# A change to a kernel

A Trainium2 kernel in Tile for eight cores. Each change is traced through the code before it is run; then its result is given, and at the end why.

## The inputs

From the reference program:

~~~python
kernel_name = 'mk_xattn_ffn_d1_seqx_r2_276421'
~~~

The reference program's inputs, by name, type and shape, before any split over the cores:

~~~text
x: bfloat16 [8, 1024, 512]
ctx_1024: bfloat16 [8, 1024, 512]
L0_xattn_Wq: bfloat16 [512, 512]
L0_xattn_bq: bfloat16 [512]
L0_xattn_Wk: bfloat16 [512, 512]
L0_xattn_bk: bfloat16 [512]
L0_xattn_Wv: bfloat16 [512, 512]
L0_xattn_bv: bfloat16 [512]
L0_xattn_Wo: bfloat16 [512, 512]
L0_xattn_bo: bfloat16 [512]
L0_ffn_expert_sel: bfloat16 [16, 512]
L0_ffn_keys: bfloat16 [16, 512, 128]
L0_ffn_values: bfloat16 [16, 128, 512]
L0_ffn_route_scale: bfloat16 [1]
~~~

## The kernel

This version passes the check below.

~~~python
import contextlib
import math
from concourse import bass, mybir
from concourse.libnrt import (PhysicalAddress, get_dma_mask_from_physical, logical_to_physical_core_id)
BF = mybir.dt.bfloat16
F32 = mybir.dt.float32
ALU = mybir.AluOpType
ACTF = mybir.ActivationFunctionType
ENG = mybir.EngineType
def input_shard_spec():
    b = ("core_a", "core_b", "hbm")
    return {"x": (b, None, None), "ctx_1024": (b, None, None)}
def kernel(tc, ins, outs):
    nc = tc.nc
    out = outs[0]
    pid = nc.sync.partition_id()
    NB, NH, HD = 8, 16, 32
    SC = 1.0 / math.sqrt(HD)
    xv = ins["x"][0].rearrange("(b p) d -> p b d", p=128)
    cv = ins["ctx_1024"][0].rearrange("(b p) d -> p b d", p=128)
    wv = {n: ins["L0_xattn_W" + n].rearrange("(c p) m -> p c m", p=128) for n in "qkvo"}
    keysv = ins["L0_ffn_keys"].rearrange("e (c p) h -> p e c h", p=128)
    valsv = ins["L0_ffn_values"].rearrange("e p d -> p e d")
    stage = [nc.dram_tensor(f"stage{c}", [7, 128, 512], BF) for c in range(NB)]
    gdr = [nc.dram_tensor(f"gdr{c}", [16, 256], BF) for c in range(4)]
    with contextlib.ExitStack() as es:
        cst = es.enter_context(tc.sbuf_pool(name="cst", bufs=1))
        wk = es.enter_context(tc.sbuf_pool(name="wk", bufs=2))
        fes = es.enter_context(contextlib.ExitStack())
        pool = {"p": fes.enter_context(tc.psum_pool(name="pf", bufs=1)), "n": 6}
        def k4(shape, name):
            return wk.tile(shape, BF, name=name, tag="k4", bufs=10)
        XT = cst.tile([128, NB, 512], BF, name="XT")
        xt = [XT[:, i, :] for i in range(NB)]
        xb = [cst.tile([128, 512], F32, name=f"xb{i}") for i in range(NB)]
        ctx = [k4([128, 4, 512], f"ctx{i}") for i in range(2)]
        W = {n: k4([128, 4, 512], f"W{n}") for n in "kqv"}
        W["o"] = cst.tile([128, 4, 512], BF, name="Wo")
        keys = cst.tile([128, 16, 4, 128], BF, name="keys")
        vals = cst.tile([128, 16, 512], BF, name="vals")
        brow = cst.tile([8, 128], BF, name="brow")
        bo_bc = cst.tile([128, 512], BF, name="bo_bc")
        bv_bc = cst.tile([128, 512], BF, name="bv_bc")
        rs_bf = cst.tile([128, 1], BF, name="rs_bf")
        sel = cst.tile([16, 512], BF, name="sel")
        es.enter_context(tc.manual_schedule(engines={ENG.PE, ENG.Activation, ENG.DVE, ENG.Pool, ENG.SP}))
        for q in range(2):
            nc.sync.dma_start(out=ctx[0][:, 2 * q:2 * q + 2], in_=cv[:, 2 * q:2 * q + 2, :])
        nc.scalar.dma_start(out=W["k"][:], in_=wv["k"])
        nc.sync.dma_start(out=XT[:, 0:4], in_=xv[:, 0:4, :])
        nc.scalar.dma_start(out=W["q"][:], in_=wv["q"])
        ident = cst.tile([128, 128], BF, name="ident")
        nc.gpsimd.memset(ident[:], 1.0)
        nc.gpsimd.affine_select(out=ident[:], in_=ident[:], pattern=[[-1, 128]], compare_op=ALU.is_equal, fill=0.0, base=0, channel_multiplier=1)
        nhalf = cst.tile([128, 1], F32, name="nhalf")
        nc.gpsimd.memset(nhalf[:], -0.5)
        for k, n in enumerate("qk"):
            nc.gpsimd.dma_start(out=brow[4 * k:4 * k + 4, :], in_=ins["L0_xattn_b" + n].rearrange("(c p) -> c p", p=128))
        nc.sync.dma_start(out=ctx[1][:], in_=cv[:, 4:8, :])
        nc.sync.dma_start(out=XT[:, 4:8], in_=xv[:, 4:8, :])
        nc.sync.dma_start(out=W["v"][:], in_=wv["v"])
        nc.gpsimd.dma_start(out=bv_bc[:], in_=ins["L0_xattn_bv"][:].partition_broadcast(128))
        nc.gpsimd.dma_start(out=sel[:], in_=ins["L0_ffn_expert_sel"][:, :])
        nc.gpsimd.dma_start(out=bo_bc[:], in_=ins["L0_xattn_bo"][:].partition_broadcast(128))
        nc.gpsimd.dma_start(out=rs_bf[:], in_=ins["L0_ffn_route_scale"][:].partition_broadcast(128))
        nc.sync.dma_start(out=W["o"][:], in_=wv["o"])
        for q in range(2):
            nc.sync.dma_start(out=keys[:, 8 * q:8 * q + 8], in_=keysv[:, 8 * q:8 * q + 8])
        for q in range(2):
            nc.sync.dma_start(out=vals[:, 8 * q:8 * q + 8], in_=valsv[:, 8 * q:8 * q + 8])
        def fp(shape, dt=F32, name="f"):
            return pool["p"].tile(shape, dt, name=name, tag="F", bufs=pool["n"])
        def ap_(shape, dt=F32, name="a"):
            return pool["p"].tile(shape, dt, name=name, tag="A", bufs=1)
        Vt = [cst.tile([128, NH, HD + 1], BF, name=f"V{j}") for j in range(NB)]
        for j in range(NB):
            nc.gpsimd.memset(Vt[j][:, :, HD:HD + 1], 1.0)
        QT = [cst.tile([128, 1024], BF, name=f"QT{m}") for m in range(4)]
        KT = [cst.tile([128, 1024], BF, name=f"KT{m}") for m in range(4)]
        def ln_stats(src):
            st = wk.tile([128, 6], F32, name="st", bufs=4)
            nc.vector.bn_stats(out=st[:], in_=src)
            mv = wk.tile([128, 2], F32, name="mv", bufs=4)
            nc.vector.bn_aggr(out=mv[:], in_=st[:])
            rstd = wk.tile([128, 1], F32, name="rstd", bufs=4)
            nc.vector.tensor_scalar(out=rstd[:], in0=mv[:, 1:2], scalar1=1e-5, scalar2=None, op0=ALU.add)
            nc.gpsimd.tensor_tensor(out=rstd[:], in0=rstd[:], in1=nhalf[:], op=ALU.pow)
            return mv, rstd
        def ln_apply(dst, src, mv, rstd):
            nc.vector.tensor_scalar(out=dst, in0=src, scalar1=mv[:, 0:1], scalar2=rstd[:], op0=ALU.subtract, op1=ALU.mult)
        def transp4(pt, src):
            for c in range(4):
                nc.tensor.transpose(pt[:, c, :], src[:, 128 * c:128 * c + 128], ident[:])
        bT = cst.tile([128, 8], F32, name="bT")
        def unit_tr(dst, src, eng):
            pt = fp([128, 4, 128], BF, "pt")
            transp4(pt, src)
            if eng == "a":
                return lambda: nc.scalar.copy(out=dst, in_=pt[:])
            return lambda: nc.vector.tensor_copy(out=dst, in_=pt[:])
        def unit_kq(T, w, bcol, src, m, hf, eng):
            p = fp([128, 512])
            for c in range(4):
                nc.tensor.matmul(p[:], W[w][:, c, 128 * m:128 * m + 128], src[:, c, :], start=(c == 0), stop=(c == 3))
            dst = T[m][:, 512 * hf:512 * hf + 512]
            if eng == "a":
                return lambda: nc.scalar.activation(out=dst, in_=p[:], func=ACTF.Identity, bias=bT[:, bcol + m:bcol + m + 1])
            return lambda: nc.vector.tensor_scalar(out=dst, in0=p[:], scalar1=bT[:, bcol + m:bcol + m + 1], scalar2=None, op0=ALU.add)
        def unit_v(cT, j):
            b = j % 4
            p = fp([128, 512])
            for c in range(4):
                nc.tensor.matmul(p[:], cT[:, c, 128 * b:128 * b + 128], W["v"][:, c, :], start=(c == 0), stop=(c == 3))
            return lambda: nc.vector.tensor_tensor(out=Vt[j][:, :, 0:HD], in0=p[:].rearrange("p (h d) -> p h d", d=HD), in1=bv_bc[:].rearrange("p (h d) -> p h d", d=HD), op=ALU.add)
        queue = []
        pend = []
        later = []
        def flush():
            while pend:
                pend.pop(0)()
        def F(n=1):
            for _ in range(n):
                if queue:
                    ev = queue.pop(0)()
                    ls = list(later)
                    later.clear()
                    flush()
                    for f in ls:
                        f()
                    pend.append(ev) if ev is not None else None
                else:
                    flush()
        cT = [None, None]
        xT = [None, None]
        mvr = {}
        for i in range(4):
            mvr[i] = ln_stats(xt[i])
        def xn_of(i):
            xn = wk.tile([128, 512], BF, name="xn", bufs=3)
            ln_apply(xn[:], xt[i], *mvr[i])
            return xn
        cT[0] = k4([128, 4, 512], "cT")
        xT[0] = k4([128, 4, 512], "xT")
        for b in range(4):
            queue.append(lambda b=b: unit_tr(cT[0][:, :, 128 * b:128 * b + 128], ctx[0][:, b, :], "a"))
        F(4)
        pb = ap_([128, 8], BF, "pb")
        nc.tensor.transpose(pb[:], brow[:], ident[0:8, 0:8])
        flush()
        nc.vector.tensor_copy(out=bT[:], in_=pb[:])
        for m in range(4):
            queue.append(lambda m=m: unit_kq(KT, "k", 4, cT[0], m, 0, "a"))
        for b in range(4):
            queue.append(lambda b=b: unit_tr(xT[0][:, :, 128 * b:128 * b + 128], xn_of(b), "v"))
        F(8)
        flush()
        cT[1] = k4([128, 4, 512], "cT")
        xT[1] = k4([128, 4, 512], "xT")
        for m in range(4):
            queue.append(lambda m=m: unit_kq(QT, "q", 0, xT[0], m, 0, "a"))
            queue.append(lambda b=m: unit_tr(cT[1][:, :, 128 * b:128 * b + 128], ctx[1][:, b, :], "a"))
        for i in range(4, 8):
            mvr[i] = ln_stats(xt[i])
        F(8)
        for b in range(4):
            queue.append(lambda b=b: unit_tr(xT[1][:, :, 128 * b:128 * b + 128], xn_of(4 + b), "v"))
        F(4)
        flush()
        psel = ap_([128, 4, 16], BF, "psel")
        for c in range(4):
            nc.tensor.transpose(psel[:, c, :], sel[:, 128 * c:128 * c + 128], ident[0:16, 0:16])
        selT = cst.tile([128, 4, 16], BF, name="selT")
        nc.vector.tensor_copy(out=selT[:], in_=psel[:])
        rs = cst.tile([128, 1], F32, name="rs")
        nc.vector.tensor_copy(out=rs[:], in_=rs_bf[:])
        fes.close()
        ps = es.enter_context(tc.psum_pool(name="ps", bufs=1))
        pool["p"], pool["n"] = ps, 2
        def add_xb(i):
            nc.gpsimd.tensor_tensor(out=xb[i][:], in0=xt[i], in1=bo_bc[:], op=ALU.add)
        for i in range(3):
            add_xb(i)
        def qv(j):
            queue.append(lambda: unit_v(cT[j // 4], j))
        def qk2(T, w, bc, src, m):
            queue.append(lambda: unit_kq(T, w, bc, src, m, 1, "v"))
        qv(0), qv(1)
        for m in range(4):
            qk2(QT, "q", 0, xT[1], m)
        qv(2)
        for m in range(4):
            qk2(KT, "k", 4, cT[1], m)
        for j in range(3, 8):
            qv(j)
        PT = {}
        def scores(j, g):
            if not 0 <= j < NB:
                return
            lo = 128 if j == 0 else 0
            hi = 256 if j == NB - 1 else 384
            q0 = 128 * (j - 1)
            s = ps.tile([128, 4, 512], F32, name="s", tag="S", bufs=1)
            for i in range(4):
                nc.tensor.matmul(s[:, i, lo:hi], KT[g][32 * i:32 * i + 32, 128 * j:128 * j + 128],
                                 QT[g][32 * i:32 * i + 32, q0 + lo:q0 + hi], start=True, stop=True,
                                 tile_position=(32 * i, 0))
            pt = wk.tile([128, 4, 384], BF, name="PT", bufs=15)
            nc.scalar.activation(out=pt[:, :, lo:hi], in_=s[:, :, lo:hi], func=ACTF.Exp, scale=SC)
            if j > 0:
                nc.gpsimd.affine_select(out=pt[:, :, 0:128], in_=pt[:, :, 0:128], pattern=[[0, 4], [1, 128]], compare_op=ALU.is_ge, fill=0.0, base=0, channel_multiplier=-1)
            if j < NB - 1:
                nc.gpsimd.affine_select(out=pt[:, :, 256:384], in_=pt[:, :, 256:384], pattern=[[0, 4], [-1, 128]], compare_op=ALU.is_ge, fill=0.0, base=0, channel_multiplier=1)
            PT[j, g] = pt
        st = {}
        def ok(b):
            return 0 <= b < NB
        def pv(b, h2):
            js = [j for j in (b - 1, b, b + 1) if ok(j)]
            o = ps.tile([128, 8, HD + 1], F32, name="o", tag="O", bufs=1)
            for k in range(8):
                h = 8 * h2 + k
                for j in js:
                    sl = 128 * (b - j + 1)
                    nc.tensor.matmul(o[:, k, :], PT[j, h // 4][:, h % 4, sl:sl + 128], Vt[j][:, h, :], start=(j == js[0]), stop=(j == js[-1]))
            st["o"] = o
        def norm(b, h2):
            o = st["o"]
            if h2 == 0:
                st["ao"] = wk.tile([128, 512], BF, name="ao", bufs=2)
            rc = wk.tile([128, 8, 1], F32, name="rc", bufs=2)
            nc.vector.reciprocal(out=rc[:], in_=o[:, :, HD:HD + 1])
            nc.vector.tensor_tensor(out=st["ao"][:, 256 * h2:256 * h2 + 256].rearrange("p (h d) -> p h d", d=HD), in0=o[:, :, 0:HD], in1=rc[:].to_broadcast([128, 8, HD]), op=ALU.mult)
        x2T = {}
        gT = {}
        gbc = {}
        def router(b, lg):
            ls = wk.tile([128, 16], F32, name="ls", bufs=2)
            nc.vector.tensor_copy(out=ls[:], in_=lg[:])
            ex = wk.tile([128, 16], F32, name="ex", bufs=2)
            nc.scalar.activation(out=ex[:], in_=lg[:], func=ACTF.Exp, scale=-1.0)
            m8 = wk.tile([128, 8], F32, name="m8", bufs=2)
            nc.vector.max(out=m8[:], in_=ls[:])
            nc.vector.tensor_scalar(out=ex[:], in0=ex[:], scalar1=1.0, scalar2=None, op0=ALU.add)
            sg = wk.tile([128, 16], F32, name="sg", bufs=2)
            nc.vector.reciprocal(out=sg[:], in_=ex[:])
            gs = wk.tile([128, 16], F32, name="gs", bufs=2)
            sm = wk.tile([128, 1], F32, name="sm", bufs=2)
            nc.vector.scalar_tensor_tensor(out=gs[:], in0=ls[:], scalar=m8[:, 3:4], in1=sg[:], op0=ALU.is_ge, op1=ALU.mult, accum_out=sm[:])
            rr = wk.tile([128, 1], F32, name="rr", bufs=2)
            nc.vector.tensor_scalar(out=rr[:], in0=sm[:], scalar1=1e-9, scalar2=None, op0=ALU.max)
            nc.vector.reciprocal(out=rr[:], in_=rr[:])
            gb = wk.tile([128, 16], BF, name="gb", bufs=2)
            nc.vector.tensor_scalar(out=gb[:], in0=gs[:], scalar1=rr[:], scalar2=rs[:], op0=ALU.mult, op1=ALU.mult)
            return gb
        cc = es.enter_context(tc.collective(replica_groups=[list(range(8))], shared_outs=[s[:] for s in stage], sems=NB))
        def send(c):
            for arm in tc.SwitchCoreId([ENG.Pool], n=128):
                lg = arm.logical
                r = lg % 8
                dst = logical_to_physical_core_id(lg - r, arm.node_id_4, trn_type="TRN2")
                me = arm.pa.phys
                if r != 0:
                    mask = get_dma_mask_from_physical(me, dst)
                    pa = PhysicalAddress.from_phys(dst)
                    cc.remote_dma(stage[c][r - 1], xt[c], remote_sem=cc.sems[c], pid=pa.pnc, routing_id=pa.rid, dma_engine_mask=mask)
                else:
                    cc.wait_entry_barrier(synchronizes=[stage[c][:]])
                    n = sum(bin(get_dma_mask_from_physical(logical_to_physical_core_id(lg + q, arm.node_id_4, trn_type="TRN2"), me)).count("1") for q in range(1, 8))
                    cc.wait_inc(cc.sems[c], n, acquire=[stage[c][:]])
        def store(cs):
            with tc.If(pid == 0):
                for c in cs:
                    nc.sync.dma_start(out=out[0, 128 * c:128 * c + 128, :], in_=xt[c])
                    nc.sync.dma_start(out=out[1:8, 128 * c:128 * c + 128, :], in_=stage[c][:])
        stores = []
        sent = {}
        def flush_stores(s):
            ready = [c for c in stores if sent.setdefault(c, s) < s]
            if ready:
                store(ready)
                for c in ready:
                    stores.remove(c)
        def queue_ffn(c):
            hT = [None, None]
            def f1(k):
                if k % 4 == 0:
                    hT[k // 4] = k4([128, 8, 256], "hT")
                p = fp([128, 2, 256])
                for u in range(2):
                    for cc_ in range(4):
                        nc.tensor.matmul(p[:, u, :], keys[:, 2 * k + u, cc_, :], x2T[c][:, cc_, :], start=(cc_ == 0), stop=(cc_ == 3))
                kk = 2 * (k % 4)
                h = hT[k // 4]
                g = gbc[c][k // 4]
                return lambda: nc.vector.scalar_tensor_tensor(out=h[:, kk:kk + 2, :], in0=p[:], scalar=0.0, in1=g[:, kk:kk + 2, :], op0=ALU.max, op1=ALU.mult)
            hold = {}
            def f2(b, k):
                i = 2 * c + b
                if k == 0:
                    hold[b] = fp([128, 512])
                p = hold[b]
                for e in range(4 * k, 4 * k + 4):
                    nc.tensor.matmul(p[:], hT[e // 8][:, e % 8, 128 * b:128 * b + 128], vals[:, e, :], start=(e == 0), stop=(e == 15))
                if k < 3:
                    return None
                def ev():
                    nc.vector.tensor_tensor(out=xt[i], in0=p[:], in1=xb[i][:], op=ALU.add)
                    later.append(lambda: send(i))
                    stores.append(i)
                return ev
            for k in range(8):
                queue.append(lambda k=k: f1(k))
            for b in range(2):
                for k in range(4):
                    queue.append(lambda b=b, k=k: f2(b, k))
        def slot(s, nf):
            b = s - 2
            a = s - 3
            flush()
            scores(s, 0)
            if ok(b):
                pv(b, 0)
            if ok(a):
                xn = wk.tile([128, 512], BF, name="xn", bufs=3)
                ln_apply(xn[:], xb[a][:], *st.pop("ln"))
                c = a // 2
                if a % 2 == 0:
                    x2T[c] = wk.tile([128, 4, 256], BF, name="x2T", bufs=3)
                    gT[c] = wk.tile([16, 256], BF, name="gT", bufs=2)
            F(nf[0])
            if ok(b):
                norm(b, 0)
            scores(s, 1)
            if ok(b):
                pv(b, 1)
            if ok(a):
                pt = ap_([128, 4, 128], BF, "pt")
                transp4(pt, xn)
            F(nf[1])
            if ok(a):
                nc.vector.tensor_copy(out=x2T[c][:, :, 128 * (a % 2):128 * (a % 2) + 128], in_=pt[:])
            if ok(b):
                norm(b, 1)
            scores(s, 2)
            if ok(a):
                lg = ap_([128, 16], F32, "lg")
                for cc_ in range(4):
                    nc.tensor.matmul(lg[:], x2T[c][:, cc_, 128 * (a % 2):128 * (a % 2) + 128], selT[:, cc_, :], start=(cc_ == 0), stop=(cc_ == 3))
            F(nf[2])
            if ok(a):
                gb = router(a, lg)
            if ok(b):
                pt = ap_([128, 4, 128], BF, "pt")
                transp4(pt, st["ao"])
                aoT = wk.tile([128, 4, 128], BF, name="aoT", bufs=2)
                nc.scalar.copy(out=aoT[:], in_=pt[:])
            scores(s, 3)
            F(nf[3])
            if ok(a):
                pg = ap_([16, 128], BF, "pg")
                nc.tensor.transpose(pg[:], gb[:], ident[:])
                nc.vector.tensor_copy(out=gT[c][:, 128 * (a % 2):128 * (a % 2) + 128], in_=pg[:])
                if a % 2 == 1:
                    nc.sync.dma_start(out=gdr[c][:], in_=gT[c][:])
                    gbc[c] = []
                    for q in range(2):
                        t = k4([128, 8, 256], "gbc")
                        nc.sync.dma_start(out=t[:], in_=gdr[c][8 * q:8 * q + 8, :].partition_broadcast(128))
                        gbc[c].append(t)
                    queue_ffn(c)
            if ok(b):
                p = ap_([128, 512])
                for cc_ in range(4):
                    nc.tensor.matmul(p[:], aoT[:, cc_, :], W["o"][:, cc_, :], start=(cc_ == 0), stop=(cc_ == 3))
            F(nf[4])
            if ok(b):
                nc.vector.tensor_tensor(out=xb[b][:], in0=p[:], in1=xb[b][:], op=ALU.add)
                st["ln"] = ln_stats(xb[b][:])
        for s in range(NB + 3):
            if s < 3:
                slot(s, [1, 1, 1, 1, 0])
            elif s < 5:
                slot(s, [1, 1, 0, 0, 0])
            else:
                slot(s, [1, 2, 2, 2, 1])
            if s in (1, 2, 3, 4, 5):
                add_xb(s + 2)
            flush_stores(s)
        k = 0
        while queue:
            F(1)
            k += 1
            if k % 4 == 0:
                flush_stores(100 + k)
        flush()
        for f in later:
            f()
        for c in list(stores):
            store([c])
~~~

## The check

Each version is built for the chip and then run in the instruction-level simulator with its race detector on. The run must end, and the outputs must be finite and agree with the reference within bounds. A version can fail by a data race, a semaphore race, a deadlock, NaN or inf, wrong values, a read of memory that it has not written, or a refusal by the build. The simulator fills memory that was never written with NaN and refuses most reads of bytes that still belong to an earlier tile. Tile gives a tile its slot at its first write; tiles of one tag take their slots in the order in which the code first writes them, while other ready work may be reordered; a deadlock over slots is found when the kernel is built.

## Change 1, to the kernel above

~~~diff
--- before.py
+++ after.py
@@ -29,11 +29,11 @@
         fes = es.enter_context(contextlib.ExitStack())
         pool = {"p": fes.enter_context(tc.psum_pool(name="pf", bufs=1)), "n": 6}
         def k4(shape, name):
-            return wk.tile(shape, BF, name=name, tag="k4", bufs=10)
+            return wk.tile(shape, BF, name=name, tag="k4", bufs=9)
         XT = cst.tile([128, NB, 512], BF, name="XT")
         xt = [XT[:, i, :] for i in range(NB)]
         xb = [cst.tile([128, 512], F32, name=f"xb{i}") for i in range(NB)]
-        ctx = [k4([128, 4, 512], f"ctx{i}") for i in range(2)]
+        ctxt = [k4([128, 4, 512], f"ctx{i}") for i in range(2)]
         W = {n: k4([128, 4, 512], f"W{n}") for n in "kqv"}
         W["o"] = cst.tile([128, 4, 512], BF, name="Wo")
         keys = cst.tile([128, 16, 4, 128], BF, name="keys")
@@ -44,10 +44,9 @@
         rs_bf = cst.tile([128, 1], BF, name="rs_bf")
         sel = cst.tile([16, 512], BF, name="sel")
         es.enter_context(tc.manual_schedule(engines={ENG.PE, ENG.Activation, ENG.DVE, ENG.Pool, ENG.SP}))
-        for q in range(2):
-            nc.sync.dma_start(out=ctx[0][:, 2 * q:2 * q + 2], in_=cv[:, 2 * q:2 * q + 2, :])
+        nc.sync.dma_start(out=ctxt[0][:, 0:2], in_=cv[:, 0:2, :])
         nc.scalar.dma_start(out=W["k"][:], in_=wv["k"])
-        nc.sync.dma_start(out=XT[:, 0:4], in_=xv[:, 0:4, :])
+        nc.sync.dma_start(out=XT[:, 0:2], in_=xv[:, 0:2, :])
         nc.scalar.dma_start(out=W["q"][:], in_=wv["q"])
         ident = cst.tile([128, 128], BF, name="ident")
         nc.gpsimd.memset(ident[:], 1.0)
@@ -56,14 +55,16 @@
         nc.gpsimd.memset(nhalf[:], -0.5)
         for k, n in enumerate("qk"):
             nc.gpsimd.dma_start(out=brow[4 * k:4 * k + 4, :], in_=ins["L0_xattn_b" + n].rearrange("(c p) -> c p", p=128))
-        nc.sync.dma_start(out=ctx[1][:], in_=cv[:, 4:8, :])
+        nc.sync.dma_start(out=XT[:, 2:4], in_=xv[:, 2:4, :])
+        nc.sync.dma_start(out=ctxt[0][:, 2:4], in_=cv[:, 2:4, :])
+        nc.sync.dma_start(out=W["v"][:], in_=wv["v"])
         nc.sync.dma_start(out=XT[:, 4:8], in_=xv[:, 4:8, :])
-        nc.sync.dma_start(out=W["v"][:], in_=wv["v"])
         nc.gpsimd.dma_start(out=bv_bc[:], in_=ins["L0_xattn_bv"][:].partition_broadcast(128))
+        nc.gpsimd.dma_start(out=bo_bc[:], in_=ins["L0_xattn_bo"][:].partition_broadcast(128))
         nc.gpsimd.dma_start(out=sel[:], in_=ins["L0_ffn_expert_sel"][:, :])
-        nc.gpsimd.dma_start(out=bo_bc[:], in_=ins["L0_xattn_bo"][:].partition_broadcast(128))
         nc.gpsimd.dma_start(out=rs_bf[:], in_=ins["L0_ffn_route_scale"][:].partition_broadcast(128))
         nc.sync.dma_start(out=W["o"][:], in_=wv["o"])
+        nc.sync.dma_start(out=ctxt[1][:], in_=cv[:, 4:8, :])
         for q in range(2):
             nc.sync.dma_start(out=keys[:, 8 * q:8 * q + 8], in_=keysv[:, 8 * q:8 * q + 8])
         for q in range(2):
@@ -78,11 +79,11 @@
         QT = [cst.tile([128, 1024], BF, name=f"QT{m}") for m in range(4)]
         KT = [cst.tile([128, 1024], BF, name=f"KT{m}") for m in range(4)]
         def ln_stats(src):
-            st = wk.tile([128, 6], F32, name="st", bufs=4)
+            st = wk.tile([128, 6], F32, name="st", bufs=8)
             nc.vector.bn_stats(out=st[:], in_=src)
-            mv = wk.tile([128, 2], F32, name="mv", bufs=4)
+            mv = wk.tile([128, 2], F32, name="mv", bufs=8)
             nc.vector.bn_aggr(out=mv[:], in_=st[:])
-            rstd = wk.tile([128, 1], F32, name="rstd", bufs=4)
+            rstd = wk.tile([128, 1], F32, name="rstd", bufs=8)
             nc.vector.tensor_scalar(out=rstd[:], in0=mv[:, 1:2], scalar1=1e-5, scalar2=None, op0=ALU.add)
             nc.gpsimd.tensor_tensor(out=rstd[:], in0=rstd[:], in1=nhalf[:], op=ALU.pow)
             return mv, rstd
@@ -98,16 +99,23 @@
             if eng == "a":
                 return lambda: nc.scalar.copy(out=dst, in_=pt[:])
             return lambda: nc.vector.tensor_copy(out=dst, in_=pt[:])
-        def unit_kq(T, w, bcol, src, m, hf, eng):
-            p = fp([128, 512])
-            for c in range(4):
-                nc.tensor.matmul(p[:], W[w][:, c, 128 * m:128 * m + 128], src[:, c, :], start=(c == 0), stop=(c == 3))
-            dst = T[m][:, 512 * hf:512 * hf + 512]
-            if eng == "a":
-                return lambda: nc.scalar.activation(out=dst, in_=p[:], func=ACTF.Identity, bias=bT[:, bcol + m:bcol + m + 1])
-            return lambda: nc.vector.tensor_scalar(out=dst, in0=p[:], scalar1=bT[:, bcol + m:bcol + m + 1], scalar2=None, op0=ALU.add)
-        def unit_v(cT, j):
-            b = j % 4
+        def unit_kq(T, w, bcol, src, q, m2, eng):
+            p = fp([128, 2, 256])
+            for u in range(2):
+                m = 2 * m2 + u
+                for c in range(4):
+                    nc.tensor.matmul(p[:, u, :], W[w][:, c, 128 * m:128 * m + 128], src[:, c, :], start=(c == 0), stop=(c == 3))
+            def ev():
+                for u in range(2):
+                    m = 2 * m2 + u
+                    dst = T[m][:, 256 * q:256 * q + 256]
+                    if eng == "a":
+                        nc.scalar.activation(out=dst, in_=p[:, u, :], func=ACTF.Identity, bias=bT[:, bcol + m:bcol + m + 1])
+                    else:
+                        nc.vector.tensor_scalar(out=dst, in0=p[:, u, :], scalar1=bT[:, bcol + m:bcol + m + 1], scalar2=None, op0=ALU.add)
+            return ev
+        def unit_v(j):
+            cT, b = cTq[j // 2], j % 2
             p = fp([128, 512])
             for c in range(4):
                 nc.tensor.matmul(p[:], cT[:, c, 128 * b:128 * b + 128], W["v"][:, c, :], start=(c == 0), stop=(c == 3))
@@ -121,7 +129,10 @@
         def F(n=1):
             for _ in range(n):
                 if queue:
-                    ev = queue.pop(0)()
+                    fn, dl = queue.pop(0)
+                    if dl < 99:
+                        flush()
+                    ev = fn()
                     ls = list(later)
                     later.clear()
                     flush()
@@ -130,68 +141,81 @@
                     pend.append(ev) if ev is not None else None
                 else:
                     flush()
-        cT = [None, None]
-        xT = [None, None]
+        cTq = {}
+        xTq = {}
         mvr = {}
-        for i in range(4):
-            mvr[i] = ln_stats(xt[i])
         def xn_of(i):
             xn = wk.tile([128, 512], BF, name="xn", bufs=3)
             ln_apply(xn[:], xt[i], *mvr[i])
             return xn
-        cT[0] = k4([128, 4, 512], "cT")
-        xT[0] = k4([128, 4, 512], "xT")
-        for b in range(4):
-            queue.append(lambda b=b: unit_tr(cT[0][:, :, 128 * b:128 * b + 128], ctx[0][:, b, :], "a"))
-        F(4)
+        def tr_c(i, eng):
+            if i % 2 == 0:
+                cTq[i // 2] = wk.tile([128, 4, 256], BF, name="cT", bufs=3)
+            return unit_tr(cTq[i // 2][:, :, 128 * (i % 2):128 * (i % 2) + 128], ctxt[i // 4][:, i % 4, :], eng)
+        def tr_x(i, eng):
+            if i % 2 == 0:
+                xTq[i // 2] = wk.tile([128, 4, 256], BF, name="xT", bufs=2)
+            return unit_tr(xTq[i // 2][:, :, 128 * (i % 2):128 * (i % 2) + 128], xn_of(i), eng)
+        def put(fn, dl=99):
+            queue.append((fn, dl))
+        for i in range(4):
+            mvr[i] = ln_stats(xt[i])
+        for i in range(2):
+            put(lambda i=i: tr_c(i, "a"))
+        F(2)
         pb = ap_([128, 8], BF, "pb")
         nc.tensor.transpose(pb[:], brow[:], ident[0:8, 0:8])
         flush()
         nc.vector.tensor_copy(out=bT[:], in_=pb[:])
-        for m in range(4):
-            queue.append(lambda m=m: unit_kq(KT, "k", 4, cT[0], m, 0, "a"))
-        for b in range(4):
-            queue.append(lambda b=b: unit_tr(xT[0][:, :, 128 * b:128 * b + 128], xn_of(b), "v"))
-        F(8)
-        flush()
-        cT[1] = k4([128, 4, 512], "cT")
-        xT[1] = k4([128, 4, 512], "xT")
-        for m in range(4):
-            queue.append(lambda m=m: unit_kq(QT, "q", 0, xT[0], m, 0, "a"))
-            queue.append(lambda b=m: unit_tr(cT[1][:, :, 128 * b:128 * b + 128], ctx[1][:, b, :], "a"))
-        for i in range(4, 8):
-            mvr[i] = ln_stats(xt[i])
-        F(8)
-        for b in range(4):
-            queue.append(lambda b=b: unit_tr(xT[1][:, :, 128 * b:128 * b + 128], xn_of(4 + b), "v"))
+        for m in range(2):
+            put(lambda m=m: unit_kq(KT, "k", 4, cTq[0], 0, m, "a"))
+        for i in range(2):
+            put(lambda i=i: tr_x(i, "v"))
         F(4)
         flush()
-        psel = ap_([128, 4, 16], BF, "psel")
-        for c in range(4):
-            nc.tensor.transpose(psel[:, c, :], sel[:, 128 * c:128 * c + 128], ident[0:16, 0:16])
-        selT = cst.tile([128, 4, 16], BF, name="selT")
-        nc.vector.tensor_copy(out=selT[:], in_=psel[:])
-        rs = cst.tile([128, 1], F32, name="rs")
-        nc.vector.tensor_copy(out=rs[:], in_=rs_bf[:])
+        for m in range(2):
+            put(lambda m=m: unit_kq(QT, "q", 0, xTq[0], 0, m, "v"))
+        F(2)
+        flush()
         fes.close()
         ps = es.enter_context(tc.psum_pool(name="ps", bufs=1))
         pool["p"], pool["n"] = ps, 2
+        selT = cst.tile([128, 4, 16], BF, name="selT")
+        rs = cst.tile([128, 1], F32, name="rs")
+        def unit_sel():
+            psel = fp([128, 4, 16], BF, "psel")
+            for c in range(4):
+                nc.tensor.transpose(psel[:, c, :], sel[:, 128 * c:128 * c + 128], ident[0:16, 0:16])
+            def ev():
+                nc.vector.tensor_copy(out=selT[:], in_=psel[:])
+                nc.vector.tensor_copy(out=rs[:], in_=rs_bf[:])
+            return ev
         def add_xb(i):
             nc.gpsimd.tensor_tensor(out=xb[i][:], in0=xt[i], in1=bo_bc[:], op=ALU.add)
-        for i in range(3):
-            add_xb(i)
-        def qv(j):
-            queue.append(lambda: unit_v(cT[j // 4], j))
-        def qk2(T, w, bc, src, m):
-            queue.append(lambda: unit_kq(T, w, bc, src, m, 1, "v"))
-        qv(0), qv(1)
-        for m in range(4):
-            qk2(QT, "q", 0, xT[1], m)
-        qv(2)
-        for m in range(4):
-            qk2(KT, "k", 4, cT[1], m)
-        for j in range(3, 8):
-            qv(j)
+        def put_q(q):
+            for i in (2 * q, 2 * q + 1):
+                put(lambda i=i: tr_x(i, "v"), 2 * q - 1)
+            for m in range(2):
+                put(lambda m=m: unit_kq(QT, "q", 0, xTq[q], q, m, "v"), 2 * q - 1)
+        def put_k(q):
+            for i in (2 * q, 2 * q + 1):
+                put(lambda i=i: tr_c(i, "v"), 2 * q)
+            for m in range(2):
+                put(lambda m=m: unit_kq(KT, "k", 4, cTq[q], q, m, "a"), 2 * q)
+        def put_v(j):
+            put(lambda: unit_v(j), max(2, j + 1))
+        put_q(1)
+        put_k(1)
+        put_v(0), put_v(1)
+        put_q(2)
+        put_v(2)
+        put(unit_sel, 3)
+        put_k(2)
+        put_v(3)
+        put_q(3)
+        put_v(4)
+        put_k(3)
+        put_v(5), put_v(6), put_v(7)
         PT = {}
         def scores(j, g):
             if not 0 <= j < NB:
@@ -309,56 +333,80 @@
                     stores.append(i)
                 return ev
             for k in range(8):
-                queue.append(lambda k=k: f1(k))
+                put(lambda k=k: f1(k))
             for b in range(2):
                 for k in range(4):
-                    queue.append(lambda b=b, k=k: f2(b, k))
-        def slot(s, nf):
+                    put(lambda b=b, k=k: f2(b, k))
+        def slot(s, T):
             b = s - 2
             a = s - 3
+            while queue and queue[0][1] <= s:
+                F(1)
             flush()
+            T = max(T, sum(1 for x in queue if x[1] <= s + 1))
+            done = [0, 0]
+            def FF():
+                done[0] += 1
+                n = (done[0] * T + 3) // 7 - done[1]
+                done[1] += n
+                F(n) if n else flush()
+            if s < 2:
+                for i in (2 * s + 4, 2 * s + 5):
+                    mvr[i] = ln_stats(xt[i])
             scores(s, 0)
             if ok(b):
                 pv(b, 0)
+            FF()
+            if ok(b):
+                norm(b, 0)
             if ok(a):
                 xn = wk.tile([128, 512], BF, name="xn", bufs=3)
                 ln_apply(xn[:], xb[a][:], *st.pop("ln"))
                 c = a // 2
                 if a % 2 == 0:
-                    x2T[c] = wk.tile([128, 4, 256], BF, name="x2T", bufs=3)
+                    x2T[c] = wk.tile([128, 4, 256], BF, name="x2T", bufs=2)
                     gT[c] = wk.tile([16, 256], BF, name="gT", bufs=2)
-            F(nf[0])
-            if ok(b):
-                norm(b, 0)
             scores(s, 1)
             if ok(b):
                 pv(b, 1)
+            FF()
+            if ok(b):
+                norm(b, 1)
             if ok(a):
                 pt = ap_([128, 4, 128], BF, "pt")
                 transp4(pt, xn)
-            F(nf[1])
+            FF()
             if ok(a):
                 nc.vector.tensor_copy(out=x2T[c][:, :, 128 * (a % 2):128 * (a % 2) + 128], in_=pt[:])
-            if ok(b):
-                norm(b, 1)
             scores(s, 2)
+            if ok(b):
+                pt = ap_([128, 4, 128], BF, "pt")
+                transp4(pt, st["ao"])
+            FF()
+            if ok(b):
+                aoT = wk.tile([128, 4, 128], BF, name="aoT", bufs=2)
+                nc.vector.tensor_copy(out=aoT[:], in_=pt[:])
             if ok(a):
                 lg = ap_([128, 16], F32, "lg")
                 for cc_ in range(4):
                     nc.tensor.matmul(lg[:], x2T[c][:, cc_, 128 * (a % 2):128 * (a % 2) + 128], selT[:, cc_, :], start=(cc_ == 0), stop=(cc_ == 3))
-            F(nf[2])
+            FF()
             if ok(a):
                 gb = router(a, lg)
-            if ok(b):
-                pt = ap_([128, 4, 128], BF, "pt")
-                transp4(pt, st["ao"])
-                aoT = wk.tile([128, 4, 128], BF, name="aoT", bufs=2)
-                nc.scalar.copy(out=aoT[:], in_=pt[:])
             scores(s, 3)
-            F(nf[3])
+            if ok(b):
+                p = ap_([128, 512])
+                for cc_ in range(4):
+                    nc.tensor.matmul(p[:], aoT[:, cc_, :], W["o"][:, cc_, :], start=(cc_ == 0), stop=(cc_ == 3))
+            FF()
+            if ok(b):
+                nc.vector.tensor_tensor(out=xb[b][:], in0=p[:], in1=xb[b][:], op=ALU.add)
+                st["ln"] = ln_stats(xb[b][:])
             if ok(a):
                 pg = ap_([16, 128], BF, "pg")
                 nc.tensor.transpose(pg[:], gb[:], ident[:])
+            FF()
+            if ok(a):
                 nc.vector.tensor_copy(out=gT[c][:, 128 * (a % 2):128 * (a % 2) + 128], in_=pg[:])
                 if a % 2 == 1:
                     nc.sync.dma_start(out=gdr[c][:], in_=gT[c][:])
@@ -368,23 +416,11 @@
                         nc.sync.dma_start(out=t[:], in_=gdr[c][8 * q:8 * q + 8, :].partition_broadcast(128))
                         gbc[c].append(t)
                     queue_ffn(c)
-            if ok(b):
-                p = ap_([128, 512])
-                for cc_ in range(4):
-                    nc.tensor.matmul(p[:], aoT[:, cc_, :], W["o"][:, cc_, :], start=(cc_ == 0), stop=(cc_ == 3))
-            F(nf[4])
-            if ok(b):
-                nc.vector.tensor_tensor(out=xb[b][:], in0=p[:], in1=xb[b][:], op=ALU.add)
-                st["ln"] = ln_stats(xb[b][:])
-        for s in range(NB + 3):
-            if s < 3:
-                slot(s, [1, 1, 1, 1, 0])
-            elif s < 5:
-                slot(s, [1, 1, 0, 0, 0])
-            else:
-                slot(s, [1, 2, 2, 2, 1])
-            if s in (1, 2, 3, 4, 5):
-                add_xb(s + 2)
+        add_xb(0)
+        for s, T in enumerate([4, 5, 6, 6, 6, 9, 9, 8, 8, 6, 5]):
+            slot(s, T)
+            if s < 7:
+                add_xb(s + 1)
             flush_stores(s)
         k = 0
         while queue:
~~~

### Trace

1. Hunks, in the diff's order.
- `k4` drops from 10 to 9 buffers, and `ctx` becomes `ctxt`.
- Load order: ctx0 and x are split into halves, `W["v"]` moves earlier, `ctxt[1]` goes after `W["o"]`, and the `bo_bc` and `sel` loads swap.
- `ln_stats` tags go from 4 to 8 buffers.
- `unit_kq` computes two m-blocks over 256 columns in one F bank. `unit_v` reads `cTq`.
- `F` pops `(fn, dl)` and flushes before `fn` when `dl < 99`.
- The prologue builds only quarter 0. New tags `cT` (3 buffers) and `xT` (2).
- `unit_sel` moves to tag F in pool `ps`. `put_q`, `put_k` and `put_v` carry deadlines.
- `slot` takes a total T, spreads it over seven `FF()` calls and reorders its stages. `x2T` drops from 3 to 2, and the aoT copy moves to DVE.
- `add_xb(s + 1)` runs after slots 0 to 6.

2. Names. Does any line still read the old `ctx`, `cT[..]` or `xT[..]`? Every reader of them (the old prologue and the `qv`/`qk2` lines) is deleted. `tr_c` reads `ctxt[i // 4][:, i % 4, :]`. Both halves of `ctxt[0]`, all of `ctxt[1]` and the three pieces of XT are loaded before any unit. `unit_v` takes only `j`, and `put_v` calls `unit_v(j)`. Closed.

3. Prologue.
- `F(2)` transposes ctx blocks 0 and 1, and the `flush()` after the `pb` transpose completes `cTq[0]`.
- `bT` is written before the K evictions read it.
- `F(4)` runs K m2=0, K m2=1, `tr_x(0)`, `tr_x(1)`. `flush()` writes `xTq[0]`, then Q runs, then another `flush()`.
- `fes.close()` therefore finds no pending reader of the `pf` pool.

After this KT and QT hold columns 0..255.

4. Is every queued unit popped before its consumer? The queue is q1(4, dl 1), k1(4, 2), v0, v1(2), q2(4, 3), v2(3), sel(3), k2(4, 4), v3(4), q3(4, 5), v4(5), k3(4, 6), v5(6), v6(7), v7(8), which is 33 units with deadlines non-decreasing. Seven FF calls give `(7T+3)//7 = T`.
- Slot 0: T=4, q1.
- Slot 1: T=max(5,6)=6, k1, v0, v1.
- Slot 2: 6, q2, v2, sel.
- Slot 3: 6, k2, v3, first of q3.
- Slot 4: 6, rest of q3, v4, two of k3. `queue_ffn(0)` follows.
- Slot 5: 9, last two of k3, v5, v6, v7, f1 0..3.
- Slot 6: 9, f1 4..7, four f2 for b=0, one for b=1.

Scores at slot s need K block s and Q blocks up to s+1. Slot 1 needs Q block 2, in q1, popped in slot 0. Slot 3 needs block 4 (q2) and slot 5 block 6 (q3). Slots 2, 4 and 6 need k1, k2 and k3. pv(b) at slot b+2 needs V[b+1], whose deadline is b+2. The opening `while queue and queue[0][1] <= s` and `flush()` enforce all of these.

5. Could a unit read a tile whose eviction is still pending? q1's first K/Q matmul reads `xTq[1]`, whose second half is pending from `tr_x(3)`. In `F`, `if dl < 99: flush()` precedes `fn()`, so that write is earlier in program order. For FFN units dl is 99: f2 k=0 reads hT elements 0..3, while the pending f1(7) writes 14 and 15. That `F` flushes before f2 k=3 reads them.

6. Statistics. mvr[4], mvr[5] are made in slot 0 and read by q2 in slot 2. mvr[6], mvr[7] are made in slot 1 and read by q3 from slot 3. Eight sets fit 8 buffers. The ninth set, in slot 2, replaces mvr[0], read in the prologue. The slot 6 set replaces mvr[4], read in slot 2, and by the slot 9 set mvr[7], last read in slot 4 (`tr_x(7)`), is released too. No cycle arises.

7. k4 with nine buffers, by first write: ctx0, Wk, Wq, Wv, ctx1, g0a, g0b, h0a, h0b fill nine. g1a and g1b (end of slot 6) take the places of ctx0 (last read slot 1) and Wq (slot 4). h1a and h1b (slot 7) take ctx1 (slot 4) and Wk (slot 5). g2a and g2b (slot 8) take Wv (v7, slot 5) and g0a. h2a follows g0b, and h2b follows h0a, whose last f2 is in slot 7. g3a and g3b at the end of slot 10 follow h0b and g1a, also finished. h3a and h3b follow g1b and h1a, finished by slot 9. All releases lie earlier in program order. h*b is written before the next gbc: the last unit popped in slots 6, 8 and 10 is never f1(0) or f1(4).

8. x2T with two buffers. x2T[2] is first written in slot 7, and f1 of c=0 ended in slot 6. Slot 7 pops 3 f2 and f1(c=1) 0..4. Slot 8 pops f1 5..7 and 5 f2. x2T[3] is written in slot 9, after x2T[1]'s last reader. cT: the fourth tile, in slot 4, replaces cT0, last read by v1 in slot 1. xT: q2's tile, in slot 2, replaces xTq[0], read in the prologue; q3's replaces xTq[1], read in slot 0. xn: at most two `tr_x` can fall between slot xn's write and its transposes, so three buffers suffice.

9. Tag A, one buffer. In a full slot the order is: xn transposes, x2T copy, ao transposes, aoT copy, lg matmul, router, p matmul, xb add, pg, gT copy. Each tile's last reader precedes the next tile's first write. `pt` is rebound only after the x2T copy. In slot 2 only the b parts run and in slot 10 only the a parts, each with its own names set. Tag O: `norm(b, 0)` precedes `pv(b, 1)`, and `norm(b, 1)` precedes the ao transposes.

10. PSUM. `ps` holds S 4 banks, O 1, F 2, A 1, which is 8. F has at most one pending and one new tile, and f2's held tile keeps to that. `unit_kq` writes two groups in one 2 KiB bank. The Trainium skill's PSUM page states that a first matmul clears the whole bank's written bits but not the data. Group u=0 is finished before u=1 starts, so it loses nothing.

11. SBUF. cT adds 6144 B, xT 4096, the statistics about 384; k4 gives back 4096 and x2T 2048, a growth near 4480 B. The sum is about 90112 for `cst` and 107072 for `wk`, 197184 B per partition. The Trainium skill's SBUF page gives about 208 KiB usable, so some 15 KiB remain.

12. Sends and stores. Block 0's eviction runs in slot 6 with f2(b=1, k=0), `flush_stores(6)` marks it, send(0) runs at the first F of slot 7, and the store follows in `flush_stores(7)`. Block 2: eviction slot 8, send slot 9, store slot 9. In the drain, block 4: eviction at k=5, send at 6, marked at 8, stored at 12. Block 7: final flush, `later`, then store. Each store follows its send. The peers' sends wait on nothing that core 0 does after its barrier.

13. Overwrite of xt by FFN results: xt[0] is rewritten in slot 6, after `tr_x(0)` and `add_xb(0)`. add_xb(7) comes after slot 6, before block 7's result. add_xb(b) precedes the slot b+2 addition. selT and rs are evicted by the start of slot 3, before the slot 3 logits and router. The DVE aoT copy reads PSUM into SBUF, which is legal.

14. Weighing. No fault stands. The riskiest new access is the just-in-time K/Q/V quarter read by `scores` and `pv`. The line `while queue and queue[0][1] <= s` with its `flush()` closes it. The tightened `k4` and `x2T` counts close by the slot counts above. The forecast is a pass, with residual doubt on the slot rotation.

Verdict before the run: it passes the check (chance of passing: 88 in 100).

### Result

The version passed the check.

## Why change 1 passed

A near version read memory that it had not written, or went out of bounds:

~~~text
concourse.bass_interp.WorkerFailure: Worker process crashed during simulation: 1 (exit code 1), 2 (exit code 1), 3 (exit code 1), 4 (exit code 1), 5 (exit code 1), 6 (exit code 1), 7 (exit code 1), 8 (exit code 1)
Worker 1 raised RuntimeError: Attempt to read data for sbuf tensor cT_403 (id: 85) accessed memory that's partially uninitialized
(The other workers' errors are in this exception's `raised`, and on stderr.)
~~~

From that version to this one:

~~~diff
--- before.py
+++ after.py
@@ -130,5 +130,8 @@
             for _ in range(n):
                 if queue:
-                    ev = queue.pop(0)[0]()
+                    fn, dl = queue.pop(0)
+                    if dl < 99:
+                        flush()
+                    ev = fn()
                     ls = list(later)
                     later.clear()
~~~

The easiest break is a K, Q or V unit popped right after the transpose whose copy it needs. In `F`, `ev = fn()` issues a unit's matmuls, and its eviction waits in `pend`. The new `if dl < 99:` / `flush()` runs that pending eviction before `fn()`.

The near version lacks it: the next unit ran first and `flush()` came after. Slot 1 has T=6, and its first three `FF()` calls pop one unit each: `tr_c(2)`, `tr_c(3)`, then the K unit that reads all of `cTq[1]`. The copy of `tr_c(3)` into columns 128 to 255 was still in `pend`, so half the tile was unwritten. The message says "partially uninitialized" of `cT_403` and gives no index. By the pop counts, of the `cT` tiles only `cTq[1]` and, in slot 3, `cTq[2]` would be read that way, by the same fault, and `cTq[1]` comes first in program order.

Slot 0 escaped because T=4 makes its fourth `FF()` pop nothing and call `flush()` between `tr_x(3)` and the first Q unit. The original kernel had the same `F`, but an explicit `flush()` stood between its transposes and their readers, as the prologue still has.

The rule comes from the code and the message: the write must be issued before the read. The rotations and deadlines also hold on recount.

On a chip. No chip run of this version is shown, and a pass in the simulator leaves that open.

The trace in hindsight. The forecast was right. Step 5 decided it, naming the `flush()` under `if dl < 99:`.

Step 5 is false in its example, "whose second half is pending from `tr_x(3)`": in slot 0, `(4*4+3)//7 - 2` is 0, so the fourth `FF()` has already flushed. The first exposed pair is `tr_c(3)` and the first K unit of slot 1.

Step 7 is false in "h1a and h1b (slot 7)": `f1(4)` is slot 7's eighth and last unit, so h1b is first written by slot 8's opening `flush()`, still ahead of g2a. Step 1 is false in listing ctx0 as newly split: the kernel before already loaded it in two halves, and the change only moves the second half later.

The pass settles the residual doubt on slot rotation and space for the simulator. No step rested on left-out lines.

To carry over. When evictions are deferred and units are spread over slots, check for each unit that reads a tile whether the last eviction into it was issued before the unit's own instructions, counting the pops per call.
